# A change to a kernel

A Trainium2 kernel in raw Bass. Each change is traced through the code before it is run; then its result is given, and at the end why.

## The inputs

The reference program's inputs, by name, type and shape:

~~~text
L0_attn_x: float32 [2, 2048, 256]
L0_attn_W_in: float32 [256, 1024]
L0_attn_conv_w: float32 [4, 1, 512]
L0_attn_conv_b: float32 [512]
L0_attn_W_x: float32 [512, 96]
L0_attn_W_dt: float32 [64, 512]
L0_attn_b_dt: float32 [512]
L0_attn_A_log: float32 [512, 16]
L0_attn_D: float32 [512]
L0_attn_W_out: float32 [512, 256]
L0_ffn_gate_w: float32 [15, 256]
L0_ffn_fc1_w: float32 [15, 512, 256]
L0_ffn_fc1_b: float32 [15, 512]
L0_ffn_geglu_mult: float32 [15, 256]
L0_ffn_fc2_w: float32 [15, 256, 256]
L0_ffn_fc2_b: float32 [15, 256]
L0_ffn_s_fc1_w: float32 [1024, 256]
L0_ffn_s_fc1_b: float32 [1024]
L0_ffn_s_geglu_mult: float32 [512]
L0_ffn_s_fc2_w: float32 [256, 512]
L0_ffn_s_fc2_b: float32 [256]
~~~

## The kernel

This version passes the check below. Parts that the changes do not touch are left out, as marked.

~~~python
import concourse.bass as bass
from concourse import mybir
from contextlib import ExitStack
def mamba_moe_block(nc, x, w_in, conv_w, conv_b, w_x, w_dt, b_dt, a_log, d_skip, w_out, gate_w,
                    packs, fc2_b, ident_in, tri_in, prio_in, restart_in, tiles_in, rows_in, out):
    fp32 = mybir.dt.float32
    u32 = mybir.dt.uint32
    ALU = mybir.AluOpType
    ACT = mybir.ActivationFunctionType
    AX = mybir.AxisListType
    P = 128
    B, L, DM = x.shape
    KM = DM // P
    ND = w_out.shape[1]
    DIN = ND * P
    R = w_dt.shape[0]
    N = a_log.shape[1] // ND
    XD = w_x.shape[2]
    TAPS = conv_w.shape[2]
    HALO = TAPS - 1
    TC = 512
    NT = TC // P
    CPB = L // TC
    NC = B * CPB
    TT = NC * NT
    E = gate_w.shape[2]
    TOPK = 3
    NF = 2
    F = NF * P
    W1, B1, W2, MU = 0, KM * 2 * F, KM * 2 * F + 2 * NF, KM * 2 * F + 2 * NF + NF * DM
    PACK = MU + NF
    ST = 256
    NST = ST // P
    NS = 2
    NG = N // NS
    DAR = 4
    SLOT_TILES = NC * NG
    MAXT = B * L // ST
# ... lines 39 to 43 left out
    def dram(name, shape):
        return nc.dram_tensor(name, shape, fp32, kind="Internal").ap()
# ... lines 46 to 48 left out
    ROW = DM + 1
    TRASH = 2 * ST
# ... lines 51 to 55 left out
    with ctx:
        def sb(name, shape, dt=fp32):
            return ctx.enter_context(nc.sbuf_tensor(name, shape, dt))
        def pb(name):
            return ctx.enter_context(nc.psum_tensor(name, [P, 512], fp32))
        def sem(name):
            return ctx.enter_context(nc.semaphore(name))
# ... lines 63 to 85 left out
        cv, u, delta, du = (region[:, i * ND * TC:(i + 1) * ND * TC].rearrange("p (d t) -> p d t", d=ND)
                            for i in range(4))
# ... lines 88 to 91 left out
        def group(i):
            return scanbuf[:, i * NS * TC:(i + 1) * NS * TC].rearrange("p (n t) -> p n t", n=NS)
        dBu, h, hC = [group(0), group(1)], [group(2), group(3)], [group(4), group(5)]
        dA = [group(6 + i) for i in range(DAR)]
# ... lines 96 to 102 left out
        Bb = [spreadbuf[:, i * NS * TC:(i + 1) * NS * TC].rearrange("p (n t) -> p n t", n=NS) for i in (0, 1)]
        Cb = [spreadbuf[:, i * NS * TC:(i + 1) * NS * TC].rearrange("p (n t) -> p n t", n=NS) for i in (2, 3)]
# ... lines 105 to 133 left out
        w2 = [w[:, W2:MU].rearrange("p (k f) -> p k f", k=NF) for w in wp]
# ... lines 135 to 140 left out
        ys = [sb(f"ys{i}", [P, NST, DM]) for i in range(2)]
        y = [pb(f"y{i}") for i in range(4)]
        fh = [pb(f"fh{i}") for i in range(3)]
        po = pb("po")
# ... lines 145 to 157 left out
        s_T = sem("xn_transposed_psum")
        s_xnT = sem("xnT_copied")
# ... lines 160 to 176 left out
        s_g = sem("shared_gelu_ready")
        s_a = sem("shared_product_ready")
# ... lines 179 to 181 left out
        s_lgT = sem("logits_made")
        s_lgTc = sem("logits_copied_to_turn")
        s_lgf = sem("logits_turned")
# ... lines 185 to 198 left out
        s_spz = sem("softplus_argument")
        s_spw = sem("softplus_sum")
        s_spt = sem("softplus_rounding")
        s_spe = sem("softplus_exp")
        s_spl = sem("softplus_log")
        s_dl = sem("delta_ready")
        s_du = sem("du_ready")
        s_dA = sem("dA_ready")
        s_dBu = sem("dBu_ready")
        s_h = sem("h_ready")
        s_st = sem("state_kept")
        s_hC = sem("hC_ready")
        s_hCv = sem("last_hC_ready")
        s_ns = sem("y_accumulated")
        s_yg = sem("y_gated")
        s_co = sem("chunk_out_ready")
        s_coc = sem("chunk_out_added")
        s_mw = [sem(f"expert_fc1_weights_{i}") for i in range(2)]
        s_mv = [sem(f"expert_fc2_weights_{i}") for i in range(2)]
        s_mx = [sem(f"slot_rows_{i}") for i in range(2)]
        s_mw2 = sem("expert_fc2_scaled")
        s_mT = sem("slot_rows_transposed")
        s_mTc = sem("slot_rowsT_copied")
        s_mf = sem("expert_fc1_ready")
        s_mg = sem("expert_gelu_ready")
        s_ma = sem("expert_product_ready")
        s_m2 = sem("expert_fc2_ready")
        s_my = sem("slot_out_copied")
# ... lines 227 to 229 left out
        s_iy = sem("output_rows_made")
        s_col = sem("output_rows_taken")
        s_used = sem("output_rows_used")
        s_gy = [sem(f"rows_gathered_{i}") for i in range(2)]
        s_ga = sem("gathered_added")
        s_gv = sem("gathered_steps")
        ROWS = (SLOT_TILES + 1) * ST // P
        RZ = 5
        GM = ND - 1
        CR = 2 * ND
        HS = 1
        H2, H4 = 2, 4
        NCONST = 15 * 16
        INIT = 6
        VFRONT = 4
        VCONV = ND * (TAPS - 1)
        fc1_banks = (*fh, po)
        def dtbank(d):
            return y[(d + 2) % 4]
        def ybank(j):
            return (fh[1], fh[2], y[0], y[1], fh[1], fh[2], y[2], y[3])[j]
        def by_tile(t):
            return t[:, :].rearrange("p (t e) -> p t e", e=E)
        def over_e(r):
            return r.unsqueeze(2).to_broadcast([P, TT, E])
        def plain(eng):
            eng.sem_inc(s_mark, 1)
        def pairs(eng):
            plain(eng)
            with eng.Fori(0, NC // 2) as i:
                for q in range(2):
                    yield i * 2 + q, q, i
        def later_pairs(eng):
            plain(eng)
            with eng.Fori(0, NC // 2 - 1) as i:
                for q in range(2):
                    yield i * 2 + (2 + q), q, i + 1
        def fours(eng):
            plain(eng)
            with eng.Fori(0, NC // 4) as i:
                for j in range(4):
                    yield i * 4 + j, j, i
        def chunks(eng):
            plain(eng)
            with eng.Fori(0, B) as b:
                for cc in range(CPB):
                    yield b * CPB + cc, cc, b
        def groups(eng, c):
            plain(eng)
            with eng.Fori(0, NG // 2) as i:
                for q in range(2):
                    yield i * 2 + q, c * NG + i * 2 + q, q, c * (NG // 2) + i
        block = ctx.enter_context(nc.Block())
        @block.sync
        def _(sp):
# ... lines 285 to 297 left out
            for c, j, turn in fours(sp):
                sp.wait_ge(s_xn, (c + 1) * NT)
                plain(sp)
                sp.wait_ge(s_T, c - 3 + CR)
                plain(sp)
                sp.dma_start(stage[j][:, :, 0:DM], xall[:, bass.ds(c * NT * DM, NT * DM)]
                             .rearrange("p (t d) -> p t d", d=DM)).then_inc(s_stage[j], 16)
            def load_sums(src, c, parity):
                sp.dma_start(xa[:, parity, :, :], src[bass.ds(c, 1)]
                             .rearrange("a p t d -> (a p) t d")).then_inc(s_xa[parity], 16)
            def store_sums(dst, c, parity, stored):
                sp.dma_start(dst[bass.ds(c, 1)].rearrange("a p t d -> (a p) t d"), xa[:, parity, :, :])\
                    .then_inc(s_xst, 16)
                sp.wait_ge(s_xst, stored * 16)
                plain(sp)
            def load_xnT(c, parity):
                sp.dma_start(xnT[parity][:, :, :], xnT_dram[bass.ds(c, 1)]
                             .rearrange("a p (k t) -> (a p) k t", k=KM)).then_inc(s_xt[parity], 16)
            partc = part.rearrange("c p (t d) -> c p t d", d=DM)
            for q in range(2):
                sp.wait_ge(s_xts[q], NC * 8 + HS)
            sp.wait_ge(s_lgf, NC + CR)
            for q in range(2):
                load_sums(xc, q, q)
# ... lines 322 to 335 left out
                sp.wait_ge(s_oc, (NC - 2 + q + 1) * 4 + H4)
                store_sums(partc, NC - 2 + q, q, NC - 2 + q + 1)
                if q == 0:
                    load_sums(partc, 0, 0)
                    load_xnT(0, 0)
            sp.wait_ge(s_slot, TOPK + 1)
            for c, cc, b in chunks(sp):
                sp.wait_ge(s_xdc, c + 1)
                sp.dma_start(bc_dram[cc % 2].rearrange("s n t -> (s n) t"), xdb[R:XD, :]).then_inc(s_bcd, 16)
                sp.wait_ge(s_bcd, (c + 1) * 16 + HS)
                for n, g, q, pair in groups(sp, c):
                    sp.wait_ge(s_h, (g - 1) * ND + CR)
                    sp.wait_ge(s_hC, (g - 1) * GM + CR)
                    plain(sp)
                    sp.wait_ge(s_hCv, g - 1 + H2)
                    plain(sp)
                    for k, t in enumerate((Bb, Cb)):
                        sp.dma_start(t[q], bc_dram[cc % 2, k, bass.ds(n * NS, NS), :].partition_broadcast(P))\
                            .then_inc(s_bcl[q], 16)
                    sp.wait_ge(s_ma, g - 1 + H2)
                    plain(sp)
                    e = sp.value_load(te[0:1, bass.ds(g, 1)], min_val=0, max_val=E - 1)
                    weights = packs[bass.ds(e, 1)].rearrange("a p w -> (a p) w")
                    sp.dma_start(wp[q][:, 0:W2], weights[:, 0:W2]).then_inc(s_mw[q], 16)
                    sp.wait_ge(s_mT, g + HS)
                    plain(sp)
                    sp.wait_ge(s_col, g + HS)
                    plain(sp)
                    sp.dma_start(xs[1 - q][:, :, :], xsl[bass.ds(g + 1, 1)].rearrange("a p t d -> (a p) t d"))\
                        .then_inc(s_mx[1 - q], 16)
                    sp.wait_ge(s_m2, g + CR)
                    sp.dma_start(wp[q][:, W2:PACK], weights[:, W2:PACK]).then_inc(s_mv[q], 16)
                following = c + 1 if cc < CPB - 1 else b * (-CPB) + CPB
                load_xnT(following, 1 - cc % 2)
                sp.wait_ge(s_coc, (c + 1) * 4 + HS)
                former = c - 1 if cc > 0 else b * (-(CPB + 1)) + NC
                store_sums(partc, former, 1 - cc % 2, c + 1 + NC)
                load_sums(partc, following, 1 - cc % 2)
            sp.wait_ge(s_coc, NC * 4 + 2 + HS)
            store_sums(partc, NC - 1, 1, 2 * NC + 1)
            load_sums(partc, 1, 1)
            plain(sp)
            with sp.Fori(0, NC // 2 - 1) as turn:
                for q in range(2):
                    c = turn * 2 + q
                    sp.wait_ge(s_ga, c + 1 + CR)
                    plain(sp)
                    store_sums(outc, c, q, c + 2 + 2 * NC)
                    load_sums(partc, c + 2, q)
            for q in range(2):
                sp.wait_ge(s_ga, NC - 2 + q + 1 + CR)
                store_sums(outc, NC - 2 + q, q, 3 * NC + q)
            sp.wait_ge(s_xt[0], (NC + 1) * 16)
        @block.tensor
        def _(pe):
            pe.wait_ge(s_const0, 32)
            def logits(c, j):
                pe.wait_ge(s_xnT, (c + 1) * KM + CR)
                pe.wait_ge(s_lgTc, c - 1 + H2)
                for m in range(KM):
                    mm = pe.matmul(fh[j % 2][0:E, :], gw[:, m, :], xnT[j % 2][:, m, :], start=(m == 0),
                                   stop=(m == KM - 1))
                mm.then_inc(s_lgT, 1)
            def turn_logits(c, j):
                pe.wait_ge(s_lgTc, c + 1 + H2)
                for t in range(NT):
                    mm = pe.matmul(po[:, bass.ds(c * (NT * E) + t * E, E)], lgT[j % 2][:, t * P:(t + 1) * P],
                                   ident[0:E, 0:E], start=True, stop=True)
                mm.then_inc(s_lgf, 1)
            for c, j, turn in fours(pe):
                pe.wait_ge(s_stage[j], (turn + 1) * 16)
                pe.wait_ge(s_xnT, (c - 1) * KM + CR)
                for t in range(NT):
                    for m in range(KM):
                        mm = pe.transpose(y[2 * (j % 2) + m][:, t * P:(t + 1) * P],
                                          stage[j][:, t, m * P:(m + 1) * P], ident[:, :])
                mm.then_inc(s_T, 1)
                if j > 0:
                    logits(c - 1, j - 1)
# ... lines 415 to 420 left out
            def rank():
                pe.wait_ge(s_init, INIT)
                pe.wait_ge(s_mask, 1)
                pe.wait_ge(s_oc, 4 + H4)
                pe.matmul(y[2][:, 0:TT * E], tri[:, :], tables[3], start=True, stop=True).then_inc(s_rank, 1)
                pe.matmul(y[3][:, 0:TT * E], ones[:, :], tables[3], start=True, stop=True).then_inc(s_rank, 1)
            def shared(c, q, turn, with_ranks=False):
                for i in range(2):
                    if with_ranks and i == 1:
                        rank()
                    w = c * 2 + i
                    if i == 0:
                        pe.wait_ge(s_xt[q], (turn + 1) * 16)
                    for k, ft in enumerate((NF, NF + 1, 0, 1)):
                        pe.wait_ge(s_g if k < NF else s_a, (w - 1) * NF + k % NF + 1 + H2)
                        for m in range(KM):
                            mm = pe.matmul(fc1_banks[k][:, :], w1[i][:, m, ft * P:(ft + 1) * P], xnT[q][:, m, :],
                                           start=(m == 0), stop=(m == KM - 1))
                        mm.then_inc(s_f1, 1)
                for i in range(2):
                    if with_ranks and i == 1:
                        pe.wait_ge(s_rkc, 1)
                    pe.wait_ge(s_a, (c * 2 + i + 1) * NF + H2)
                    for half in range(2):
                        pe.wait_ge(s_oc, c * 4 + i * 2 + half - 3 + H4)
                        for t in range(2):
                            tok = (half * 2 + t) * P
                            for f in range(NF):
                                mm = pe.matmul(y[i * 2 + half][:, t * DM:(t + 1) * DM], act[i][:, f, tok:tok + P], w2[i][:, f, :],
                                               start=(f == 0), stop=(f == NF - 1))
                        mm.then_inc(s_o, 1)
            pe.wait_ge(s_const, NCONST)
            pe.wait_ge(s_lgc, 1)
            pe.wait_ge(s_ws2, 2)
            shared(0, 0, 0)
            shared(1, 1, 0, with_ranks=True)
            for c, q, turn in later_pairs(pe):
                shared(c, q, turn)
            def state_sum(d, g):
                if d < GM:
                    pe.wait_ge(s_hC, g * GM + d + 1 + CR)
                else:
                    pe.wait_ge(s_hCv, g + 1 + H2)
                for i in range(NS):
                    mm = pe.matmul(y[d][:, :], ident[:, :], hC[d % 2 if d < GM else 2][:, i, :], start=False, stop=False,
                                   skip_group_check=True)
                mm.then_inc(s_ns, 1)
            pe.wait_ge(s_made, 1 + ND)
            def turn_rows(i, arrived):
                pe.wait_ge(s_mx[i], arrived)
                for t in range(NST):
                    for m in range(KM):
                        mm = pe.transpose(fh[0][:, m * ST + t * P:m * ST + (t + 1) * P],
                                          xs[i][:, t, m * P:(m + 1) * P], ident[:, :])
                mm.then_inc(s_mT, 1)
            def expert_in(i, bank, first):
                for f in range(NF):
                    ft = first + f
                    for m in range(KM):
                        mm = pe.matmul(fh[bank][:, f * ST:(f + 1) * ST], w1[i][:, m, ft * P:(ft + 1) * P],
                                       xsT[i][:, m, :], start=(m == 0), stop=(m == KM - 1))
                mm.then_inc(s_mf, 1)
            def expert_out(i):
                for t in range(NST):
                    for f in range(NF):
                        mm = pe.matmul(po[:, t * DM:(t + 1) * DM], act[i][:, f, t * P:(t + 1) * P], w2[i][:, f, :],
                                       start=(f == 0), stop=(f == NF - 1))
                mm.then_inc(s_m2, 1)
            def project(c):
                pe.wait_ge(s_yg, (c + 1) * ND + H4)
                for half in range(2):
                    for t in range(2):
                        tok = (half * 2 + t) * P
                        for d in range(ND):
                            mm = pe.matmul(fh[1 + half][:, t * DM:(t + 1) * DM], gated[:, d, tok:tok + P], wout[:, d, :],
                                           start=(d == 0), stop=(d == ND - 1))
                    mm.then_inc(s_co, 1)
            pe.wait_ge(s_oc, NC * 4 + H4)
            turn_rows(0, 16)
            for c, cc, b in chunks(pe):
                pe.wait_ge(s_xt[cc % 2], (b * (CPB // 2) + (cc // 2 + 1 + NC // 2)) * 16)
                pe.wait_ge(s_ma, c * NG + H2)
                def in_project(j, former):
                    if former is not None:
                        pe.wait_ge(s_ipc, c * 2 * ND + former + 1)
                    for m in range(KM):
                        mm = pe.matmul(ybank(j)[:, :], win[:, m, j * P:(j + 1) * P], xnT[cc % 2][:, m, :],
                                       start=(m == 0), stop=(m == KM - 1))
                    mm.then_inc(s_ip, 1)
                in_project(0, None)
                in_project(1, None)
# ... lines 512 to 520 left out
                for d in range(ND):
                    pe.wait_ge(s_u, c * ND + d + 1)
                    mm = pe.matmul(y[0][0:XD, :], wx[:, d, :], u[:, d, :], start=(d == 0), stop=(d == ND - 1))
                mm.then_inc(s_xd, 1)
                pe.wait_ge(s_cc, c + 1)
                for t in range(NT):
                    mm = pe.transpose(y[1][0:E + 1, t * P:(t + 1) * P], combc[:, t, :], ident[:, :])
                mm.then_inc(s_ct, 1)
                pe.wait_ge(s_xdc, c + 1)
                for d in range(ND):
                    if d == ND - 1:
                        pe.wait_ge(s_ctc, c + 1 + HS)
                    pe.matmul(dtbank(d)[:, :], wdt[:, d * P:(d + 1) * P], xdb[0:R, :],
                              start=True, stop=True).then_inc(s_dt, 1)
                for half in range(2):
                    for t in range(2):
                        tok = (half * 2 + t) * P
                        mm = pe.matmul(fh[1 + half][:, t * DM:(t + 1) * DM], combT[:, tok:tok + P], b2[:, :],
                                       start=True, stop=True)
                    mm.then_inc(s_co, 1)
                pe.wait_ge(s_coc, c * 4 + 2 + HS)
                project(c - 1)
                pe.wait_ge(s_spz, (c + 1) * ND)
                for d in range(ND):
                    pe.matmul(y[d][:, :], dskip[:, d, :], u[:, d, :], start=True, stop=False,
                              skip_group_check=True)
                pe.wait_ge(s_coc, (c + 1) * 4 + HS)
                for n, g, q, pair in groups(pe, c):
                    pe.wait_ge(s_mTc, g + 1)
                    pe.wait_ge(s_mw[q], (pair + 1) * 16)
                    pe.wait_ge(s_ma, g + H2)
                    expert_in(q, 1, NF)
                    turn_rows(1 - q, (pair + 1 + q) * 16)
                    state_sum(0, g)
                    expert_in(q, 2, 0)
                    state_sum(1, g)
                    pe.wait_ge(s_mw2, g + HS)
                    pe.wait_ge(s_my, g + 1 + HS)
                    expert_out(1 - q)
                    state_sum(2, g)
                    state_sum(3, g)
            pe.wait_ge(s_my, SLOT_TILES + 1 + HS)
            pe.wait_ge(s_mw2, SLOT_TILES + HS)
            pe.wait_ge(s_ma, SLOT_TILES + H2)
            expert_out(1)
            project(NC - 1)
        @block.scalar
        def _(sa):
            sa.wait_ge(s_var, 1)
            sa.activation(dev[:, :], var[:, :], ACT.Sqrt).then_inc(s_sd, 1)
            sa.wait_ge(s_init, INIT)
            slots_by_p = x_slots.rearrange("(p r) d -> p r d", p=P)
            def zero_fill(first, rows):
                sa.dma_start(slots_by_p[:, bass.ds(first, rows), :], zero[:, :].unsqueeze(1).to_broadcast([P, rows, ROW]))\
                    .then_inc(s_zf, 16)
            def copy_logits(c, j):
                sa.wait_ge(s_lgT, c + 1 + H2)
                sa.wait_ge(s_lgf, c - 1 + CR)
                sa.activation(lgT[j % 2], fh[j % 2][0:E, :], ACT.Copy).then_inc(s_lgTc, 1)
            for c, j, turn in fours(sa):
                q = j % 2
                sa.wait_ge(s_T, c + 1 + CR)
                sa.wait_ge(s_lgT, c - 1 + H2)
                sa.wait_ge(s_xts[q], (turn * 2 + j // 2) * 16 + HS)
                for m in range(KM):
                    sa.activation(xnT[q][:, m, :], y[2 * q + m][:, :], ACT.Copy).then_inc(s_xnT, 1)
                sa.wait_ge(s_xnT, (c + 1) * KM + CR)
                sa.dma_start(xnT_dram[bass.ds(c, 1)].rearrange("a p (k t) -> (a p) k t", k=KM), xnT[q][:, :, :])\
                    .then_inc(s_xts[q], 16)
# ... lines 590 to 601 left out
            for c, q, turn in pairs(sa):
                for i in range(2):
                    w = c * 2 + i
                    sa.wait_ge(s_oc, c * 4 + i * 2 - 2 + H4)
                    for f in range(NF):
                        sa.wait_ge(s_f1, w * 2 * NF + f + 1)
                        sa.activation(act[i][:, f, :], fh[f][:, :], ACT.Gelu,
                                      bias=wp[i][:, B1 + NF + f:B1 + NF + f + 1]).then_inc(s_g, 1)
            def copy_rowsT(i, g):
                sa.wait_ge(s_mT, g + 1 + HS)
                sa.activation(xsT[i][:, :, :], fh[0][:, :].rearrange("p (k s) -> p k s", k=KM), ACT.Copy)\
                    .then_inc(s_mTc, 1)
            def copy_out(g, q):
                sa.wait_ge(s_m2, g + CR)
                sa.wait_ge(s_used, g - 1 + H2)
                sa.activation(ys[q][:, :, :], po[:, :].rearrange("p (t d) -> p t d", d=DM), ACT.Copy)\
                    .then_inc(s_my, 1)
            sa.wait_ge(s_made, 1 + ND)
            sa.wait_ge(s_oc, NC * 4 + H4)
            for c, cc, b in chunks(sa):
                sa.wait_ge(s_halo, c + HS)
                def take(j):
                    sa.wait_ge(s_ip, c * 2 * ND + j + 1)
                    if j < ND:
                        i = sa.activation(xr[:, j, HALO:], ybank(j)[:, :], ACT.Copy)
                    else:
                        i = sa.activation(sres[:, j - ND, :], ybank(j)[:, :], ACT.Silu)
                    i.then_inc(s_ipc, 1)
                def conv_silu(d):
                    sa.wait_ge(s_cv, c * ND + d + 1)
                    sa.activation(u[:, d, :], cv[:, d, :], ACT.Silu).then_inc(s_u, 1)
                for j in range(ND):
# ... lines 634 to 642 left out
                sa.wait_ge(s_xd, c + 1)
                sa.wait_ge(s_bcd, c * 16 + HS)
                sa.activation(xdb[:, :], y[0][0:XD, :], ACT.Copy).then_inc(s_xdc, 1)
                sa.wait_ge(s_ct, c + 1)
                sa.activation(combT[:, :], y[1][0:E + 1, :], ACT.Copy).then_inc(s_ctc, 1)
                for d in range(ND):
                    sa.wait_ge(s_dt, c * ND + d + 1)
# ... lines 650 to 653 left out
                for d in range(ND):
                    sa.wait_ge(s_spw, c * ND + d + 1)
                    sa.activation(spl[:, d, :], spw[:, d, :], ACT.Ln).then_inc(s_spl, 1)
                sa.wait_ge(s_co, (c + 1) * 4 + HS)
                sa.wait_ge(s_dl, (c + 1) * ND)
                def decay(d, g, n):
                    sa.wait_ge(s_h, g * ND + d - (DAR - 1) + CR)
                    for i in range(NS):
                        e = sa.activation(dA[d % DAR][:, i, :], delta[:, d, :], ACT.Exp,
                                          scale=am[:, bass.ds(n * NS + (d * N + i), 1)])
                    e.then_inc(s_dA, 1)
                for n, g, q, pair in groups(sa, c):
                    copy_rowsT(q, g)
                    decay(0, g, n)
                    decay(1, g, n)
                    decay(2, g, n)
                    copy_out(g, q)
                    decay(3, g, n)
                    sa.wait_ge(s_mv[q], (pair + 1) * 16)
                    for f in range(NF):
                        e = sa.activation(w2[q][:, f, :], w2[q][:, f, :], ACT.Copy, scale=wp[q][:, MU + f:MU + f + 1])
                    e.then_inc(s_mw2, 1)
                    sa.wait_ge(s_mf, g * 2 + 1)
                    sa.wait_ge(s_m2, g + CR)
                    for f in range(NF):
                        e = sa.activation(act[q][:, f, 0:ST], fh[1][:, f * ST:(f + 1) * ST], ACT.Gelu,
                                          bias=wp[q][:, B1 + NF + f:B1 + NF + f + 1])
                    e.then_inc(s_mg, 1)
            for i in range(2):
# ... lines 683 to 686 left out
            for c, q, turn in pairs(sa):
                sa.wait_ge(s_ga, c - 1 + CR)
                plain(sa)
                for k in range(TOPK):
                    sa.dma_start(gy[q][:, k * NT:(k + 1) * NT, :], yr[k, bass.ds(c, 1)]
                                 .rearrange("a p t d -> (a p) t d")).then_inc(s_gy[q], 16)
        @block.gpsimd
        def _(gp):
            gp.memset(zero[:, :], 0.0).then_inc(s_init, 1)
            gp.memset(ones[:, :], 1.0).then_inc(s_init, 1)
            gp.memset(one_e[:, :], 1.0).then_inc(s_init, 1)
            gp.memset(comb[:, :], 1.0).then_inc(s_init, 1)
            gp.memset(gated, 0.0).then_inc(s_init, 1)
            gp.memset(col[1][:, :], 0.0).then_inc(s_init, 1)
            for q in (s_T, s_xnT, s_lgf, s_ga, s_h, s_hC, s_ns, s_m2):
                gp.sem_inc(q, CR)
            for q in (s_g, s_a, s_ma, s_hCv, s_st, s_iy, s_used, s_lgT, s_lgTc):
                gp.sem_inc(q, H2)
            for q in (s_oc, s_yg):
                gp.sem_inc(q, H4)
            for q in (s_halo, s_col, s_bcd, s_coc, s_ctc, s_mT, s_mw2, s_my, s_co):
                gp.sem_inc(q, HS)
            for q in s_xts:
                gp.sem_inc(q, HS)
            gp.wait_ge(s_T, NC + CR)
            gp.wait_ge(s_zf, (NC + 1) * 16)
            plain(gp)
            with gp.Fori(0, NC // 4) as turn:
                for j in range(4):
# ... lines 716 to 719 left out
                for k in range(TOPK):
                    gp.wait_ge(s_slot, k + 1)
                    plain(gp)
                    for j in range(4):
# ... lines 724 to 734 left out
                        for t in range(NT):
                            gp.indirect_dma_start(x_slots[:, :],
                                                  bass.IndirectOffsetOnAxis(ix[j][:, k * NT + t:k * NT + t + 1], 0),
                                                  stage[j][:, t, :], None).then_inc(s_sc[j], 16)
                for j in range(4):
                    gp.wait_ge(s_sc[j], (turn + 1) * (TOPK * NT * 16))
                plain(gp)
            gp.tensor_copy(iy[0][:, :], trash[0]).then_inc(s_iy0, 1)
            gp.wait_ge(s_iy0, 1)
            def scatter(g, q):
                gp.wait_ge(s_my, g + 1 + HS)
                plain(gp)
                gp.wait_ge(s_iy, g + H2)
                plain(gp)
                for t in range(NST):
                    gp.indirect_dma_start(y_rows[:, :], bass.IndirectOffsetOnAxis(iy[q][:, t:t + 1], 0),
                                          ys[q][:, t, :], None).then_inc(s_mys[q], 16)
            for c, cc, b in chunks(gp):
                for n, g, q, pair in groups(gp, c):
                    scatter(g, q)
                    gp.wait_ge(s_mys[q], (pair + 1) * (NST * 16))
                    gp.sem_inc(s_used, 1)
            for i in range(2):
                scatter(SLOT_TILES + i, i)
        @block.vector
        def _(dv):
            class Steps:
                before, steps = 0, 0
                def done(self, ins):
                    ins.then_inc(s_v, 1)
                    self.steps += 1
                def settle(self):
                    dv.wait_ge(s_v, self.before + self.steps)
                def chain(self, ins):
                    self.done(ins)
                    self.settle()
# ... lines 771 to 799 left out
            for d in range(ND):
                dv.tensor_scalar(dskip[:, d, :], ident[:, :], dsk[:, d:d + 1], None, ALU.mult).then_inc(s_made, 1)
            dv.wait_ge(s_ws, 32)
            def scale_w2(i, inc_sem):
                for f in range(NF):
                    m = dv.tensor_scalar(w2[i][:, f, :], w2[i][:, f, :], wp[i][:, MU + f:MU + f + 1], None, ALU.mult)
                m.then_inc(inc_sem, 1)
# ... lines 807 to 812 left out
            def choose(k):
                left = sm if k else sc
                fr.chain(dv.tensor_reduce(top[:, k, :], left, AX.X, ALU.max))
                fr.chain(dv.tensor_tensor(by_tile(eq), left, over_e(top[:, k, :]), ALU.is_equal))
                fr.chain(dv.tensor_tensor(by_tile(eq), by_tile(eq), pr, ALU.mult))
                fr.chain(dv.tensor_reduce(rb[:, :], by_tile(eq), AX.X, ALU.max))
                fr.chain(dv.tensor_tensor(oh[k], by_tile(eq), over_e(rb[:, :]), ALU.is_equal))
                fr.chain(dv.scalar_tensor_tensor(out=tables[2], in0=tables[4 + k], scalar=-2.0,
                                                 in1=tables[2] if k else tables[0], op0=ALU.mult, op1=ALU.add))
            def multiply(c, i):
                for f in range(NF):
                    w = c * 2 + i
                    dv.wait_ge(s_f1, w * 2 * NF + NF + f + 1)
                    dv.wait_ge(s_g, w * NF + f + 1 + H2)
                    a = act[i][:, f, :]
                    dv.scalar_tensor_tensor(out=a, in0=fc1_banks[NF + f][:, :], scalar=wp[i][:, B1 + f:B1 + f + 1],
                                            in1=a, op0=ALU.add, op1=ALU.mult).then_inc(s_a, 1)
            def add_shared(c, q, turn, i):
                dv.wait_ge(s_xa[q], (turn + 1) * 16)
                for k in (2 * i, 2 * i + 1):
                    dv.wait_ge(s_o, c * 4 + k + 1)
                    dv.wait_ge(s_oc, c * 4 + k + H4)
                    half = k % 2
                    rows = xa[:, q, 2 * half:2 * half + 2, :]
                    dv.tensor_tensor(rows, rows, y[k][:, :].rearrange("p (t d) -> p t d", d=DM), ALU.add)\
                        .then_inc(s_oc, 1)
            dv.wait_ge(s_lgf, NC + CR)
            fr.chain(dv.tensor_copy(tables[0], po[:, 0:TT * E]))
            dv.sem_inc(s_lgc, 1)
# ... lines 842 to 852 left out
            add_shared(0, 0, 0, 0)
            dv.tensor_scalar(tables[3], tables[2], 0.0, None, ALU.is_lt).then_inc(s_mask, 1)
            fr.chain(dv.tensor_tensor(ra[:, :], top[:, 0, :], top[:, 1, :], ALU.add))
            fr.chain(dv.tensor_tensor(ra[:, :], ra[:, :], top[:, 2, :], ALU.add))
# ... lines 857 to 896 left out
            big3 = big[:, :].rearrange("p (g e) -> p g e", e=E)
            fr.chain(dv.tensor_tensor(big3, tiles[:, :].unsqueeze(2).to_broadcast([P, SLOT_TILES, E]),
                                      incl[:, :].unsqueeze(1).to_broadcast([P, SLOT_TILES, E]), ALU.is_ge))
            fr.chain(dv.tensor_reduce(tef[:, :], big3, AX.X, ALU.add))
            dv.tensor_scalar(te[:, :], tef[:, :], float(E - 1), None, ALU.min).then_inc(s_slot, 1)
            dv.wait_ge(s_am, 1)
            dv.tensor_scalar(am[:, :], am[:, :], -1.0, None, ALU.mult).then_inc(s_made, 1)
            for c, q, turn in later_pairs(dv):
                for i in range(2):
                    multiply(c, i)
                for i in range(2):
                    add_shared(c, q, turn, i)
            def drive(d, g, q):
                dv.tensor_tensor(dBu[d % 2], du[:, d:d + 1, :].to_broadcast([P, NS, TC]), Bb[q], ALU.mult)\
                    .then_inc(s_dBu, 1)
            def scan(d, g, n):
                k = g * ND + d
                dv.wait_ge(s_dBu, k + 1)
                dv.wait_ge(s_dA, k + 1)
                dv.wait_ge(s_st, k - 1 + H2)
                if d == 1:
                    dv.wait_ge(s_hCv, g + H2)
                else:
                    dv.wait_ge(s_hC, g * GM + (0, None, 1, 2)[d] + CR)
                for i in range(NS):
                    at = bass.ds(n * NS + (d * N + i), 1)
                    hs = dv.tensor_tensor_scan(h[d % 2][:, i, :], dA[d % DAR][:, i, :], dBu[d % 2][:, i, :],
                                               state[:, at], ALU.mult, ALU.add)
                hs.then_inc(s_h, 1)
            def output_rows(i, g):
                dv.wait_ge(s_used, g + H2)
                dv.tensor_tensor(iy[i][:, :], col[i][:, :], trash[i], ALU.max).then_inc(s_iy, 1)
            def take_rows(q, pair):
                dv.wait_ge(s_mx[q], (pair + 1) * 16)
                plain(dv)
                dv.tensor_copy(col[q][:, :], xs[q][:, :, DM]).then_inc(s_col, 1)
            def keep(d, g, n):
                dv.wait_ge(s_h, g * ND + d + 1 + CR)
                plain(dv)
                dv.tensor_copy(state[:, bass.ds(n * NS + d * N, NS)], h[d % 2][:, :, TC - 1]).then_inc(s_st, 1)
            def read_out(d, g, q):
                k = g * ND + d
                dv.wait_ge(s_h, k + 1 + CR)
                if d < GM:
                    dv.wait_ge(s_ns, k - (3 if d == 1 else 1) + CR)
                    dv.tensor_tensor(hC[d % 2], h[d % 2], Cb[q], ALU.mult).then_inc(s_hC, 1)
                else:
                    dv.wait_ge(s_ns, g * ND + CR)
                    dv.tensor_tensor(hC[2], h[1], Cb[q], ALU.mult).then_inc(s_hCv, 1)
            def add_out(q, k, before):
                dv.wait_ge(s_co, before + 1 + HS)
                dv.wait_ge(s_coc, before + HS)
                half = k % 2
                rows = xa[:, q, 2 * half:2 * half + 2, :]
                dv.tensor_tensor(rows, rows, fh[1 + half][:, :].rearrange("p (t d) -> p t d", d=DM), ALU.add)\
                    .then_inc(s_coc, 1)
            before = fr.steps
            for j in range(4):
                dv.wait_ge(s_sc[j], NC * TOPK * NT * 4)
            for c, cc, b in chunks(dv):
                fr.before, fr.steps = before + c * (VFRONT + VCONV), 0
                dv.wait_ge(s_ctc, c + HS)
                plain(dv)
                dv.tensor_copy(combc[:, :, :], comb[:, bass.ds(c * (NT * (E + 1)), NT * (E + 1))]
                               .rearrange("p (t e) -> p t e", e=E + 1)).then_inc(s_cc, 1)
                if cc == 0:
                    dv.wait_ge(s_halo, c + HS)
                    dv.wait_ge(s_st, c * (NG * ND) + H2)
                    dv.memset(xr[:, :, 0:HALO], 0.0).then_inc(s_zero, 1)
                    dv.memset(state[:, :], 0.0).then_inc(s_zero, 1)
                    dv.wait_ge(s_zero, (b + 1) * 2)
                for pair in range(0, ND, 2):
# ... lines 969 to 972 left out
                    for k in range(1, TAPS):
                        for d in (pair, pair + 1):
                            dv.wait_ge(s_v, fr.before + fr.steps - 1 + (d - pair if k == TAPS - 1 else 0))
                            s = dv.scalar_tensor_tensor(out=cv[:, d, :], in0=xr[:, d, k:k + TC],
                                                        scalar=cw[:, d, k:k + 1], in1=cv[:, d, :], op0=ALU.mult,
# ... lines 978 to 982 left out
                dv.wait_ge(s_cv, (c + 1) * ND)
                dv.tensor_copy(xr[:, :, 0:HALO], xr[:, :, TC:TC + HALO]).then_inc(s_halo, 1)
                for d in range(ND):
                    dv.wait_ge(s_spa, c * ND + d + 1)
# ... lines 987 to 991 left out
                for d in range(ND):
                    dv.wait_ge(s_spe, c * ND + d + 1)
                    dv.tensor_scalar(spw[:, d, :], spe[:, d, :], 1.0, None, ALU.add).then_inc(s_spw, 1)
                for d in range(ND):
                    dv.wait_ge(s_spw, c * ND + d + 1)
# ... lines 997 to 1006 left out
                for d in range(ND):
                    dv.wait_ge(s_dl, c * ND + d + 1)
                    dv.tensor_tensor(du[:, d, :], delta[:, d, :], u[:, d, :], ALU.mult).then_inc(s_du, 1)
                dv.wait_ge(s_xst, NC * 16)
                for k in range(2, 4):
                    add_out(1 - cc % 2, k, c * 4 + k)
                assert fr.steps == VFRONT + VCONV, fr.steps
                dv.wait_ge(s_du, (c + 1) * ND)
                dv.wait_ge(s_st, c * NG * ND + H2)
                for n, g, q, pair in groups(dv, c):
                    dv.wait_ge(s_bcl[q], (pair + 1) * 32)
                    drive(0, g, q)
                    drive(1, g, q)
                    output_rows(1 - q, g)
                    take_rows(q, pair)
                    scan(0, g, n)
                    scan(1, g, n)
                    read_out(0, g, q)
                    drive(2, g, q)
                    keep(0, g, n)
                    read_out(1, g, q)
                    drive(3, g, q)
                    keep(1, g, n)
                    scan(2, g, n)
                    scan(3, g, n)
                    read_out(2, g, q)
                    keep(2, g, n)
                    dv.wait_ge(s_mf, (g + 1) * 2)
                    dv.wait_ge(s_mg, g + 1)
                    for f in range(NF):
                        a = act[q][:, f, 0:ST]
                        m = dv.scalar_tensor_tensor(out=a, in0=fh[2][:, f * ST:(f + 1) * ST],
                                                    scalar=wp[q][:, B1 + f:B1 + f + 1], in1=a, op0=ALU.add,
                                                    op1=ALU.mult)
                    m.then_inc(s_ma, 1)
                    read_out(3, g, q)
                    keep(3, g, n)
                for d in range(ND):
                    dv.wait_ge(s_ns, (c + 1) * NG * ND - (ND - 1) + d + CR)
                    dv.tensor_tensor(gated[:, d, :], sres[:, d, :], y[d][:, :], ALU.mult).then_inc(s_yg, 1)
            dv.wait_ge(s_col, SLOT_TILES + HS)
            output_rows(1, SLOT_TILES)
            for k in range(2, 4):
                add_out(1, k, NC * 4 + k - 2)
            for c, q, turn in pairs(dv):
                dv.wait_ge(s_xa[q], (turn + (1 + NC)) * 16)
                dv.wait_ge(s_gy[q], (turn + 1) * (TOPK * 16))
                for k in range(TOPK):
                    if k:
                        dv.wait_ge(s_gv, c * ((TOPK - 1) * NT) + k * NT)
                    for t in range(NT):
# ... lines 1058 to 1063 left out
                        elif t == NT - 1:
                            m.then_inc(s_ga, 1)
def kernel(**inputs):
    import numpy as _np
# ... lines 1068 to 1071 left out
    P = 128
    E = a["ffn_gate_w"].shape[0]
    DM = a["attn_x"].shape[2]
    F = a["ffn_fc2_w"].shape[2]
    FS = a["ffn_s_fc2_w"].shape[1]
    def parts(m):
        return _np.ascontiguousarray(_np.swapaxes(m.reshape(m.shape[0] // P, P, *m.shape[1:]), 0, 1))
    def half(m, lo, axis=0):
        return _np.take(m, range(lo, lo + F), axis=axis)
# ... lines 1081 to 1083 left out
    mult = [m for m in a["ffn_geglu_mult"]]
# ... lines 1085 to 1090 left out
    def columns(vectors):
        v = _np.stack(vectors)
        return _np.ascontiguousarray(v.reshape(-1, P).T)
    def pack(w1, w2, b, m):
        return _np.concatenate([parts(_np.ascontiguousarray(w1.T)).reshape(P, -1),
                                columns([b]), parts(_np.ascontiguousarray(w2.T)).reshape(P, -1), columns([m])], 1)
    T = a["attn_x"].shape[0] * a["attn_x"].shape[1] // P
    restart = _np.ones((P, E, T), _np.float32)
    restart[:, :, 0] = 0
    TOPK, NT, TRASH = 3, 4, 512
# ... lines 1101 to 1103 left out
    data = {
# ... lines 1105 to 1113 left out
        "prio": _np.tile(_np.arange(E, 0, -1, dtype=_np.float32), (P, T)),
        "restart": restart.reshape(P, -1), "tiles": _np.tile(_np.arange(64, dtype=_np.float32), (P, 1)),
# ... lines 1116 to 1119 left out
    for name, v in data.items():
        v = _np.ascontiguousarray(v)
        arrays[f"in_{name}"] = v
        args.append(nc.dram_tensor(f"in_{name}", v.shape, _mybir.dt.from_np(v.dtype), kind="ExternalInput").ap())
    args.append(nc.dram_tensor("out", a["attn_x"].shape, _mybir.dt.float32, kind="ExternalOutput").ap())
# ... lines 1125 to 1128 left out
~~~

## The check

Each version is built for the chip and then run in the instruction-level simulator with its race detector on. The run must end, and the outputs must be finite and agree with the reference within bounds. A version can fail by a data race, a semaphore race, a deadlock, NaN or inf, wrong values, a read of memory that it has not written, or a refusal by the build. The simulator fills memory that was never written with NaN and refuses most reads of bytes that still belong to an earlier tile. The race detector takes semaphore waits and drains, with what follows from them, as order. Queue order serves between TensorE's matmuls and transposes, except in the row-tile case below; on another engine it does not order a compute instruction's write after an earlier compute instruction's read, whatever the distance. It also counts as data races, when nothing orders them, two engines on one PSUM bank and 32-partition quadrant, reads included; two matmuls from different row tiles of one tiling mode into one bank and quadrant; and two Pool instructions in which different Q7 cores both read or both write the same 16 partitions, the cores being counted from each operand's start partition. A wait on an engine's compute instruction covers its earlier compute instructions. Most reads of SBUF or PSUM bytes last written under another tensor's name are refused, padding included.

## Change 1, to the kernel above

~~~diff
--- before.py
+++ after.py
@@ -208,7 +208,7 @@
         s_h = sem("h_ready")
         s_st = sem("state_kept")
         s_hC = sem("hC_ready")
-        s_hCv = sem("last_hC_ready")
+        s_hCp = sem("first_half_of_hC_ready")
         s_ns = sem("y_accumulated")
         s_yg = sem("y_gated")
         s_co = sem("chunk_out_ready")
@@ -345,9 +345,9 @@
                 sp.wait_ge(s_bcd, (c + 1) * 16 + HS)
                 for n, g, q, pair in groups(sp, c):
                     sp.wait_ge(s_h, (g - 1) * ND + CR)
-                    sp.wait_ge(s_hC, (g - 1) * GM + CR)
+                    sp.wait_ge(s_hC, (g - 1) * ND + CR)
                     plain(sp)
-                    sp.wait_ge(s_hCv, g - 1 + H2)
+                    sp.wait_ge(s_hCp, (g - 1) * GM + CR)
                     plain(sp)
                     for k, t in enumerate((Bb, Cb)):
                         sp.dma_start(t[q], bc_dram[cc % 2, k, bass.ds(n * NS, NS), :].partition_broadcast(P))\
@@ -457,10 +457,9 @@
             for c, q, turn in later_pairs(pe):
                 shared(c, q, turn)
             def state_sum(d, g):
+                pe.wait_ge(s_hC, g * ND + d + 1 + CR)
                 if d < GM:
-                    pe.wait_ge(s_hC, g * GM + d + 1 + CR)
-                else:
-                    pe.wait_ge(s_hCv, g + 1 + H2)
+                    pe.wait_ge(s_hCp, g * GM + d + 1 + CR)
                 for i in range(NS):
                     mm = pe.matmul(y[d][:, :], ident[:, :], hC[d % 2 if d < GM else 2][:, i, :], start=False, stop=False,
                                    skip_group_check=True)
@@ -483,7 +482,7 @@
             def expert_out(i):
                 for t in range(NST):
                     for f in range(NF):
-                        mm = pe.matmul(po[:, t * DM:(t + 1) * DM], act[i][:, f, t * P:(t + 1) * P], w2[i][:, f, :],
+                        mm = pe.matmul(fh[0][:, t * DM:(t + 1) * DM], act[i][:, f, t * P:(t + 1) * P], w2[i][:, f, :],
                                        start=(f == 0), stop=(f == NF - 1))
                 mm.then_inc(s_m2, 1)
             def project(c):
@@ -550,13 +549,14 @@
                     pe.wait_ge(s_mw[q], (pair + 1) * 16)
                     pe.wait_ge(s_ma, g + H2)
                     expert_in(q, 1, NF)
+                    pe.wait_ge(s_my, g + 1 + HS)
                     turn_rows(1 - q, (pair + 1 + q) * 16)
+                    expert_in(q, 2, 0)
                     state_sum(0, g)
-                    expert_in(q, 2, 0)
+                    pe.wait_ge(s_mw2, g + HS)
+                    pe.wait_ge(s_mTc, g + 2)
+                    expert_out(1 - q)
                     state_sum(1, g)
-                    pe.wait_ge(s_mw2, g + HS)
-                    pe.wait_ge(s_my, g + 1 + HS)
-                    expert_out(1 - q)
                     state_sum(2, g)
                     state_sum(3, g)
             pe.wait_ge(s_my, SLOT_TILES + 1 + HS)
@@ -614,10 +614,11 @@
             def copy_out(g, q):
                 sa.wait_ge(s_m2, g + CR)
                 sa.wait_ge(s_used, g - 1 + H2)
-                sa.activation(ys[q][:, :, :], po[:, :].rearrange("p (t d) -> p t d", d=DM), ACT.Copy)\
+                sa.activation(ys[q][:, :, :], fh[0][:, :].rearrange("p (t d) -> p t d", d=DM), ACT.Copy)\
                     .then_inc(s_my, 1)
             sa.wait_ge(s_made, 1 + ND)
             sa.wait_ge(s_oc, NC * 4 + H4)
+            copy_rowsT(0, 0)
             for c, cc, b in chunks(sa):
                 sa.wait_ge(s_halo, c + HS)
                 def take(j):
@@ -663,11 +664,11 @@
                                           scale=am[:, bass.ds(n * NS + (d * N + i), 1)])
                     e.then_inc(s_dA, 1)
                 for n, g, q, pair in groups(sa, c):
-                    copy_rowsT(q, g)
+                    copy_out(g, q)
                     decay(0, g, n)
                     decay(1, g, n)
+                    copy_rowsT(1 - q, g + 1)
                     decay(2, g, n)
-                    copy_out(g, q)
                     decay(3, g, n)
                     sa.wait_ge(s_mv[q], (pair + 1) * 16)
                     for f in range(NF):
@@ -698,9 +699,9 @@
             gp.memset(comb[:, :], 1.0).then_inc(s_init, 1)
             gp.memset(gated, 0.0).then_inc(s_init, 1)
             gp.memset(col[1][:, :], 0.0).then_inc(s_init, 1)
-            for q in (s_T, s_xnT, s_lgf, s_ga, s_h, s_hC, s_ns, s_m2):
+            for q in (s_T, s_xnT, s_lgf, s_ga, s_h, s_hC, s_hCp, s_ns, s_m2):
                 gp.sem_inc(q, CR)
-            for q in (s_g, s_a, s_ma, s_hCv, s_st, s_iy, s_used, s_lgT, s_lgTc):
+            for q in (s_g, s_a, s_ma, s_st, s_iy, s_used, s_lgT, s_lgTc):
                 gp.sem_inc(q, H2)
             for q in (s_oc, s_yg):
                 gp.sem_inc(q, H4)
@@ -749,11 +750,23 @@
                 for t in range(NST):
                     gp.indirect_dma_start(y_rows[:, :], bass.IndirectOffsetOnAxis(iy[q][:, t:t + 1], 0),
                                           ys[q][:, t, :], None).then_inc(s_mys[q], 16)
+            def read_out(d, g, q):
+                k = g * ND + d
+                gp.wait_ge(s_ns, k - (3 if d == 1 else 1) + CR)
+                plain(gp)
+                gp.wait_ge(s_h, k + 1 + CR)
+                plain(gp)
+                gp.wait_ge(s_dBu, k + 2)
+                plain(gp)
+                gp.tensor_tensor(hC[d % 2][:, 0, :], h[d % 2][:, 0, :], Cb[q][:, 0, :], ALU.mult).then_inc(s_hCp, 1)
             for c, cc, b in chunks(gp):
                 for n, g, q, pair in groups(gp, c):
                     scatter(g, q)
+                    read_out(0, g, q)
+                    read_out(1, g, q)
                     gp.wait_ge(s_mys[q], (pair + 1) * (NST * 16))
                     gp.sem_inc(s_used, 1)
+                    read_out(2, g, q)
             for i in range(2):
                 scatter(SLOT_TILES + i, i)
         @block.vector
@@ -907,20 +920,22 @@
                 for i in range(2):
                     add_shared(c, q, turn, i)
             def drive(d, g, q):
-                dv.tensor_tensor(dBu[d % 2], du[:, d:d + 1, :].to_broadcast([P, NS, TC]), Bb[q], ALU.mult)\
-                    .then_inc(s_dBu, 1)
+                dv.wait_ge(s_h, g * ND + d - 1 + CR)
+                dv.tensor_tensor(dBu[d % 2][:, 1, :], du[:, d, :], Bb[q][:, 1, :], ALU.mult)
+                dv.wait_ge(s_h, g * ND + d + CR)
+                dv.tensor_tensor(po[:, :], du[:, d, :], Bb[q][:, 0, :], ALU.mult).then_inc(s_dBu, 1)
             def scan(d, g, n):
                 k = g * ND + d
                 dv.wait_ge(s_dBu, k + 1)
                 dv.wait_ge(s_dA, k + 1)
                 dv.wait_ge(s_st, k - 1 + H2)
-                if d == 1:
-                    dv.wait_ge(s_hCv, g + H2)
-                else:
-                    dv.wait_ge(s_hC, g * GM + (0, None, 1, 2)[d] + CR)
+                dv.wait_ge(s_hC, k - 1 + CR)
+                if d != 1:
+                    dv.wait_ge(s_hCp, g * GM + (0, None, 1, 2)[d] + CR)
                 for i in range(NS):
                     at = bass.ds(n * NS + (d * N + i), 1)
-                    hs = dv.tensor_tensor_scan(h[d % 2][:, i, :], dA[d % DAR][:, i, :], dBu[d % 2][:, i, :],
+                    hs = dv.tensor_tensor_scan(h[d % 2][:, i, :], dA[d % DAR][:, i, :],
+                                               dBu[d % 2][:, i, :] if i else po[:, :],
                                                state[:, at], ALU.mult, ALU.add)
                 hs.then_inc(s_h, 1)
             def output_rows(i, g):
@@ -939,10 +954,10 @@
                 dv.wait_ge(s_h, k + 1 + CR)
                 if d < GM:
                     dv.wait_ge(s_ns, k - (3 if d == 1 else 1) + CR)
-                    dv.tensor_tensor(hC[d % 2], h[d % 2], Cb[q], ALU.mult).then_inc(s_hC, 1)
+                    dv.tensor_tensor(hC[d % 2][:, 1, :], h[d % 2][:, 1, :], Cb[q][:, 1, :], ALU.mult).then_inc(s_hC, 1)
                 else:
                     dv.wait_ge(s_ns, g * ND + CR)
-                    dv.tensor_tensor(hC[2], h[1], Cb[q], ALU.mult).then_inc(s_hCv, 1)
+                    dv.tensor_tensor(hC[2], h[1], Cb[q], ALU.mult).then_inc(s_hC, 1)
             def add_out(q, k, before):
                 dv.wait_ge(s_co, before + 1 + HS)
                 dv.wait_ge(s_coc, before + HS)
@@ -1016,18 +1031,18 @@
                 for n, g, q, pair in groups(dv, c):
                     dv.wait_ge(s_bcl[q], (pair + 1) * 32)
                     drive(0, g, q)
-                    drive(1, g, q)
                     output_rows(1 - q, g)
                     take_rows(q, pair)
                     scan(0, g, n)
+                    drive(1, g, q)
                     scan(1, g, n)
                     read_out(0, g, q)
+                    keep(0, g, n)
                     drive(2, g, q)
-                    keep(0, g, n)
+                    scan(2, g, n)
                     read_out(1, g, q)
+                    keep(1, g, n)
                     drive(3, g, q)
-                    keep(1, g, n)
-                    scan(2, g, n)
                     scan(3, g, n)
                     read_out(2, g, q)
                     keep(2, g, n)
~~~

### Trace

1. Hunks in diff order.
 - Semaphore `s_hCv` goes and `s_hCp` comes. SP's guard on Bb/Cb reloads now uses `s_hC` at ND a group and `s_hCp` at GM a group.
 - `state_sum` waits on `s_hC`, and on `s_hCp` for d < 3.
 - `expert_out` moves from `po` to `fh[0]`. PE's group order and its `s_my` wait move, and an `s_mTc` wait is added.
 - `copy_out` reads `fh[0]`. `copy_rowsT(0, 0)` is hoisted, and the later ones run a group ahead.
 - Pool seeds `s_hCp` with CR and gains `read_out` for half 0 of hC.
 - `drive` writes half 1 to `dBu` and half 0 to `po`; `scan` reads `po` for i = 0. DVE `read_out` keeps half 1 for d < 3. DVE's group order moves.

2. Constants: four y banks are indexed by d, so ND = 4 and GM = 3. CR = 8, H2 = 2, HS = 1. Seeds below are left out of the counts.

3. New operands. `gp.tensor_tensor(hC[d % 2][:, 0, :], h..., Cb...)` has only SBUF operands, so Pool's lack of a PSUM port does not matter. `po[:, :]` is [P, 512] fp32 and is written by a DVE multiply of two SBUF inputs: a 4-byte write, legal by the Trainium skill's PSUM page. In the scan, `dA` is in SBUF and `po` is the only PSUM tensor input; that page allows one, and pointer scalars do not count. All operands are full 128-partition tensors. Shapes agree at 512 columns.

4. Can turned rows and expert output collide in `fh[0]`? Both fill all 512 columns. Before the chunks, `turn_rows(0, 16)` makes s_mT 1 and `copy_rowsT(0, 0)` waits for 1 and makes s_mTc 1. In group 0, `copy_out(0)` passes s_m2 >= 0 and reads `fh[0]`, holding turned rows. Those bytes are written, and iy[0] sends them to trash rows. s_my becomes 1.
 PE's group 0 waits s_mTc >= 1, then s_my >= 1, and only then overwrites `fh[0]` with `turn_rows(1, ...)`, making s_mT 2. ACT's `copy_rowsT(1, 1)` waits s_mT >= 2 and makes s_mTc 2. PE waits s_mTc >= 2 and runs `expert_out(1)`, s_m2 = 1. `copy_out(1)` waits s_m2 >= 1. Each handover of the bank has its wait.

5. Group g = 5 in the same way: s_my >= 6 is `copy_out(5)`; the turn makes s_mT 7; `copy_rowsT(0, 6)` waits 7 and makes s_mTc 7 = g + 2; `expert_out` makes s_m2 6; `copy_out(6)` needs 6. At the end, PE waits s_my >= SLOT_TILES + 1, so the last expert output was taken before `expert_out(1)` overwrites it. ACT's closing loop body is left out and is not changed by the diff.

6. xsT[1-q] is overwritten by `copy_rowsT(1-q, g+1)`. Its former reader is `expert_in` of group g-1. The s_mT increment comes from PE's turn in group g, after those matmuls, and PE matmuls complete in order. That closes it. xsT's declaration is left out; its contents now live across a chunk's front, and nothing printed writes it there.

7. Does anyone else still touch `po` once DVE writes it? PE's printed users are `turn_logits` and `shared`, both before the chunk loop. The last `shared` write to `po` is read by DVE's `multiply`. Is that read ordered before `drive(0, 0)` writes? PE waits `s_a` before the output matmuls that raise `s_o`, and `add_shared` waits `s_o`. The read is therefore finished. No ACT read of `po` remains in print after the change.

8. `drive` against `scan`, with k = 4g + d. The dBu half is rewritten after s_h >= k-1, so scan k-2, its previous reader, has ended. `po` is rewritten after s_h >= k, so scan k-1 has ended. The scan waits s_dBu >= k+1, raised on the second multiply, which covers the first. At g = 0, d = 0 the seed meets both. With a single `po`, order must be drive, scan, drive, scan; the new group has exactly drive 0, scan 0, drive 1, scan 1, drive 2, scan 2, drive 3, scan 3.

9. h reuse. `s_hC` now counts four a group in order 0, 1, 2, 3.
 - scan 0 waits s_hC >= 4g-1 (DVE read_out 2 of g-1) and s_hCp >= 3g (Pool's read_out 2): h[0] is free.
 - scan 1 waits s_hC >= 4g, read_out 3. Pool's older read of h[1] was covered by scan 3 of g-1, which waited s_hCp >= 3(g-1)+2.
 - scan 2 waits s_hC >= 4g+1 and s_hCp >= 3g+1; scan 3 waits 4g+2 and 3g+2.
 `keep` needs s_st >= k-1; the new order places keep 0 before scan 2 and keep 1 before scan 3.

10. hC reuse. Pool's read_out 0 waits s_ns >= 4g-1, state_sum 2 of g-1, the last reader of hC[0]. Read_out 1 waits 4g-2, state_sum 1. Read_out 2 waits 4g+1, state_sum 0 of g. DVE uses the same values on the other half. `state_sum` waits s_hC >= 4g+d+1 and s_hCp >= 3g+d+1, so both writers have finished. For d = 3, DVE alone writes both halves.

11. Does Pool see Cb and h? It waits s_h >= k+1; DVE had waited s_bcl before its scans, so the load is ordered too. SP reloads Cb[q] only after s_hC >= 4(g-1) and s_hCp >= 3(g-1), all readers of group g-2. Bb is covered by s_h >= 4(g-1), since each scan waited for its drive. Consecutive Pool multiplies have the same start partition, so no two cores share 16 partitions.

12. Suspected cycle: DVE scan 2 needs Pool read_out 0, which comes after `scatter(g)`. Scatter needs s_my for `copy_out(g)`, which needs s_m2 >= g (PE group g-1) and s_used >= g-1 (Pool group g-2), and s_iy >= g, made by `output_rows` of g-1. All are earlier. Pool read_out 0 also waits s_dBu >= 4g+2, drive 1, placed before scan 2. Read_out 1 needs 4g+3, drive 2, before scan 3. Read_out 2 needs 4g+4, drive 3, which waits only scan 2.

13. The PE side of that question: state_sum 0 needs read_out 0, and DVE's read_out 2 needs state_sum 0. PE reaches it after s_my, `s_mx` and the two `expert_in`; none awaits group g's later DVE work. `expert_out` then waits s_mTc >= g+2, behind decay 0 and 1, which need s_h of g-1 only. State_sum 3 needs read_out 3, behind s_mg; ACT's Gelu awaits s_mf and s_m2 >= g. `output_rows(1-q, g)` needs s_used >= g, Pool group g-1 past read_out 1. No ring closes.

14. Last trip and chunk edge. DVE waits s_ns to the group total before `gated`; PE waited s_hCp there, so Pool's reads have ended before the next front. `s_hCp` is raised by Pool alone, seed and multiplies, in order, so no wait can be met by a rival increment. Every printed use of `s_hCv` is replaced.

15. Weighing. The riskiest access is the single `po` operand buffer, closed by `dv.wait_ge(s_h, g * ND + d + CR)`; next is shared `fh[0]`, closed by `pe.wait_ge(s_mTc, g + 2)` and `pe.wait_ge(s_my, g + 1 + HS)`. What remains is the unseen placement of xsT. The forecast is a pass.

Verdict before the run: it passes the check (chance of passing: 84 in 100).

### Result

The version passed the check. It also gave the right result on a Trainium2 chip.

## Why change 1 passed

A near version failed with a data race:

~~~text
RaceCondition: Single-core race (core 0)
WRITE(po) without proper synchronization with prior op READ(po) which is DVE instruction #256, but this WRITE is only synchronized with DVE instructions through #253.
Prior Instruction I-6030 : DVE TensorScalarPtr out=[dt.float32@scanbuf_set+2048:[[11264, 128], [1, 512]]] in=[dt.float32@scanbuf_set+6144:[[11264, 128], [1, 512]], dt.float32@state_set:R[DVE_tmp_6035][[64, 128], [1, 1]], dt.float32@po_set:[[512, 128], [1, 512]]] op0=AluOpType.mult reverse0=False op1=AluOpType.add reverse1=False apply_transpose=False is_tensor_scalar_addr=False is_scalar_tensor_tensor=True is_tensor_tensor_scan=True negate_second_output=False 
[cut]
~~~

From that version to this one:

~~~diff
--- before.py
+++ after.py
@@ -921,6 +921,8 @@
                     add_shared(c, q, turn, i)
             def drive(d, g, q):
-                dv.tensor_tensor(po[:, :], du[:, d, :], Bb[q][:, 0, :], ALU.mult)
-                dv.tensor_tensor(dBu[d % 2][:, 1, :], du[:, d, :], Bb[q][:, 1, :], ALU.mult).then_inc(s_dBu, 1)
+                dv.wait_ge(s_h, g * ND + d - 1 + CR)
+                dv.tensor_tensor(dBu[d % 2][:, 1, :], du[:, d, :], Bb[q][:, 1, :], ALU.mult)
+                dv.wait_ge(s_h, g * ND + d + CR)
+                dv.tensor_tensor(po[:, :], du[:, d, :], Bb[q][:, 0, :], ALU.mult).then_inc(s_dBu, 1)
             def scan(d, g, n):
                 k = g * ND + d
~~~

The easiest place to break is `po`. Change 1 gives half 0 of every drive this one buffer, where the passing kernel alternated `dBu[0]` and `dBu[1]`. There, reuse of a `dBu` buffer came after a `read_out` that waits on `s_h` for the scan that had read it. With one buffer, `drive(1)` rewrites `po` straight after `scan(0)` read it, both on DVE.

The check's rule decides: off TensorE, queue order does not order a compute instruction's write after an earlier compute instruction's read. The line that supplies the order is `dv.wait_ge(s_h, g * ND + d + CR)` before the `po` multiply. For d = 1 it asks for 4g + 1 above the seed. `scan(0)` raises that count on its second half, and the wait covers the half that read `po`.

The near version wrote `po` first in `drive`, with neither `s_h` wait. Its message names the read, DVE #256. Output offset 2048 is half 0 of `h[0]` and input offset 6144 is half 0 of `dA[0]`, so it is a `scan(0)`. The unnamed write is likely `drive(1)`. Sync through #253 fits the scan's own `s_dBu` wait, with two DVE instructions between.

The trace in hindsight. The forecast was right. Step 8 decided it: it sets both `s_h` waits against the former readers of `dBu` and `po`, and the near version's message confirms the `po` risk. Recounted, the values in steps 4, 5 and 8 to 13 agree with the code. One attribution is false: at the end of step 9 it is `scan`, not `keep`, that waits for `s_st` at k-1; `keep` waits on `s_h` and raises `s_st`. The order that step 9 draws from it stands. Step 6 rested in part on the left-out declaration of `xsT`, and steps 5 and 7 on ACT's left-out closing loop and on printed users of `po` only; the pass in the simulator settles these for the check. The chip run gave the right result, but the near version's race is not run there.

To carry over. When a change replaces alternating buffers by a single one that the same Vector queue writes and reads, check that each rewrite comes after a wait, direct or through another engine's wait, on a semaphore raised by the former reader or by a later compute instruction of its engine, or after an explicit drain. Queue order alone does not satisfy the race detector there.
